# A change to a kernel

A Trainium2 kernel in raw Bass. Each change is traced through the code before it is run; then its result is given, and at the end why.

## The inputs

From the reference program:

~~~python
kernel_name = 'mk_conv_preact_d4_conv_nchw64_r2_c9aec5'
~~~

The reference program's inputs, by name, type and shape:

~~~text
x: float32 [4, 32, 96, 96]
L0_conv_w_qkv: float32 [96, 32]
L0_conv_rel_h: float32 [1, 14, 1, 4]
L0_conv_rel_w: float32 [1, 1, 14, 4]
L1_conv_W_ih: float32 [512, 32]
L1_conv_W_hh: float32 [512, 128]
L1_conv_b_ih: float32 [512]
L1_conv_b_hh: float32 [512]
L1_conv_W_lin: float32 [32, 128]
L1_conv_b_lin: float32 [32]
L2_conv_p_w: float32 [18, 32, 3, 3]
L2_conv_p_b: float32 [18]
L2_conv_m_w: float32 [9, 32, 3, 3]
L2_conv_m_b: float32 [9]
L2_conv_conv_w: float32 [32, 32, 3, 3]
L3_conv_M: float32 [8, 8]
~~~

## The kernel

This version passes the check below. Parts that the changes do not touch are left out, as marked.

~~~python
import itertools
from contextlib import ExitStack
import concourse.bass as bass
from concourse import mybir
F32 = mybir.dt.float32
BF16 = mybir.dt.bfloat16
I32 = mybir.dt.int32
U32 = mybir.dt.uint32
ALU = mybir.AluOpType
ACT = mybir.ActivationFunctionType
AX = mybir.AxisListType
P = 128
B, C, H, W = 4, 32, 96, 96
J = 4
R = H // J
HALO = 3
XR = R + 2 * HALO
GN_EPS = 1e-5
BLOCK = 8
WIN = BLOCK + 2 * HALO
HEADS = 4
D = C // HEADS
NB = 6
KEYS = WIN * WIN
HKEYS = KEYS // 2
HWIN = WIN // 2
QS = BLOCK * BLOCK
SCOLS = NB * BLOCK + 2 * HALO
NTERM = 6
ROWS = NTERM * 2 * D
NT = R // BLOCK
NG = 2 * NT
NU = NG * J
KR = 4
SLOTS = 3
PSLOTS = 4
K_TERMS = (slice(0, 3), slice(3, 5), slice(5, 6))
STORES = 6
HID = 128
CHUNKS = ((0, 8), (8, 24), (24, 48), (48, 96))
# ... lines 41 to 47 stand in the diff
NOFF = 2 * NTAP
NOUT = NOFF + NTAP
BLK = 32
# ... lines 51 to 57 stand in the diff
GUNITS = NCOL
NGRP = UNITS // GUNITS
# ... lines 60 to 71 stand in the diff
FIRST = 4
HALVES = ((0, FIRST), (FIRST, NPAIR))
USES = ((("q", 0), ("o", 0), ("o", 1)), (("k", 0), ("k", 1)), (("v", 0), ("v", 1)), (("v", 2),))
def use_at(G, b, s):
    if s >= len(USES[b]):
# ... lines 77 to 84 left out
def misc_order():
    order = []
    for G in range(2):
# ... lines 88 to 91 left out
    for U in range(NU):
        for s in range(3):
            if s == 2 and U + 2 < NU:
# ... lines 95 to 98 left out
MISC = misc_order()
NM = len(MISC)
MISC_NUMBER = {use: n for n, use in enumerate(MISC)}
def due_units():
    stages = [(6 + 3 * NU + W + PREP_POINTS, 0)]
    for p in range(1, B):
        stages += [(6 + 3 * NU, ATTENDED[p]), (W, STEPPED[p]), (PREP_POINTS, PREPARED[p])]
# ... lines 106 to 114 left out
def convolution_points(due):
    convolve_at, add_at = [], []
    for k in range(B * NGRP):
        at = first_point(due, GUNITS * (k + 1)) + 2
        if k % ADDS == 0 and k:
            at = max(at, add_at[-1] + 1)
        convolve_at.append(at)
        if k % ADDS == ADDS - 1:
# ... lines 123 to 129 stand in the diff
PREPARED = (0, 66, 138, 210)
SHARED = (213, 216, 230)
REST = (10, 58 + FLUSH)
DUE = due_units()
CONVOLVE_AT, ADD_AT = convolution_points(DUE)
def network(nc, x_in, l0, l1, l2, l3, out):
# ... lines 136 to 141 left out
    q_parts = nc.dram_tensor("q_parts", [2, P, NTERM, NB * 2 * QS], BF16, kind="Internal").ap()
    x_parts = nc.dram_tensor("x_parts", [P, 3, W, R], BF16, kind="Internal").ap()
    ctx = ExitStack()
    with ctx:
        def sb(name, shape, dt=F32, where=ctx):
            return where.enter_context(nc.sbuf_tensor(name, shape, dt))
# ... lines 148 to 157 left out
        hrows = sb("hrows", [P, 2, 2, 2, C])
# ... lines 159 to 162 left out
        wout = sb("wout", [P, NTAP, J * C])
        obias = sb("obias", [P, 1])
# ... lines 165 to 175 left out
        index = sb("index", [P, SLOTS2, CH, NTAP], I32)
        weight = sb("weight", [P, SLOTS2, CH, NTAP, 4])
        got = sb("got", [P, RING, NTAP, 4 * C])
        red = sb("red", [P, NTAP, 2 * C])
        samp = sb("samp", [P, NTAP, C])
        turned = sb("turned", [P, 2, NTAP, GN])
# ... lines 182 to 188 left out
        with ExitStack() as a0:
# ... lines 190 to 193 left out
            q32 = sb("q32", [P, NB, 2, QS], where=a0)
            qp = sb("qp", [P, 3, NB, 2, QS], BF16, where=a0)
            kst = sb("kst", [P, KR, 2, NB, KEYS], BF16, where=a0)
            qst = sb("qst", [P, KR, 2, NB, 2, QS], BF16, where=a0)
            v = sb("v", [HKEYS, 2, NB * 2, J, HEADS, D + 1], where=a0)
            pt = sb("pt", [HKEYS, PSLOTS, 2, 2, 2 * QS], where=a0)
            mx = sb("mx", [P, 2, 2, NB], where=a0)
            mparts = sb("mparts", [2 * NB, 2, 2, P], BF16, where=a0)
            osb = sb("osb", [P, J, BLOCK * NB * BLOCK], where=a0)
            sums_in = sb("sums_in", [P, 2, 2, BLOCK * NB * BLOCK // 2], where=a0)
        with ExitStack() as a1:
            xs = sb("xs", [P, J, W, R], BF16, where=a1)
# ... lines 206 to 208 left out
            gc = sb("gc", [HID, 2, W], where=a1)
# ... lines 210 to 212 left out
            ones = sb("ones", [96, 2 * W], BF16, where=a1)
            whh = sb("whh", [HID, 4 * HID], where=a1)
            wlin = sb("wlin", [HID, C], where=a1)
        with ExitStack() as a2:
            near = sb("near", [P, TROWS + 1, PADW + 1], where=a2)
            tab = sb("tab", [PADW, TROWS, J, 4 * C], where=a2)
            base = sb("base", [P, NCH, CH, NOFF], where=a2)
            cw = sb("cw", [P, NTAP, J * BLK], where=a2)
            ot = sb("ot", [P, CH * BLK], where=a2)
            raw = sb("raw", [P, CH, BLK], where=a2)
            pos = sb("pos", [P, CH, NOFF], where=a2)
            posi = sb("posi", [P, CH, NOFF], I32, where=a2)
            flo = sb("flo", [P, CH, NOFF], where=a2)
            gt = sb("gt", [P, CH, NOFF], where=a2)
            frac = sb("frac", [P, CH, NOFF], where=a2)
            rest = sb("rest", [P, CH, NOFF], where=a2)
            mask = sb("mask", [P, CH, NTAP], where=a2)
            mx0 = sb("mx0", [P, CH, NTAP], where=a2)
            mx1 = sb("mx1", [P, CH, NTAP], where=a2)
# ... lines 232 to 234 left out
        bank0 = ctx.enter_context(nc.psum_tensor("bank0", [P, 512], F32))
        gates_all = ctx.enter_context(nc.psum_tensor("gates", [P, 2048], F32))
        last = [ctx.enter_context(nc.psum_tensor(f"bank{i}", [P, 512], F32)) for i in range(5, 8)]
        bank = [bank0[:, :]] + [gates_all[:, 512 * i:512 * (i + 1)] for i in range(4)] + [b[:, :] for b in last]
        out_ps = [bank[0][:, ADDS * GN * i:ADDS * GN * (i + 1)] for i in range(2)]
        mean_ps = bank[0][:, 2 * ADDS * GN:2 * ADDS * GN + 1]
        var_ps = bank[0][:, 2 * ADDS * GN + 1:2 * ADDS * GN + 2]
        s_ps = bank[1:3]
# ... lines 243 to 248 stand in the diff
        turn_ps = bank[1:5]
        off_ps = bank[5:7]
        t_ps = bank[1:3]
        o_ps = bank[3:5]
        x_loaded = [[sem(f"x_loaded{p}{i}") for i in range(3)] for p in range(B)]
# ... lines 254 to 275 left out
        misc_done = sem("misc_done")
# ... lines 277 to 294 left out
        pv_read = sem("pv_read")
        sums_in_done = sem("sums_in_done")
# ... lines 297 to 306 left out
        bias_ones = sem("bias_ones")
        cell_zero = sem("cell_zero")
# ... lines 309 to 325 left out
        near_pads = sem("near_pads")
# ... lines 327 to 331 left out
        off_done = sem("off_done")
        off_out = sem("off_out")
# ... lines 334 to 354 left out
        def wait(eng, s, value):
            if value > 0:
                eng.wait_ge(s, value)
        def windows_of(strip_rows):
            (part, parts), (row, rows), (col, _) = strip_rows.ap
            return bass.AP(strip_rows.tensor, strip_rows.offset, [[part, parts], [BLOCK * col, NB], [row, rows], [col, WIN]])
# ... lines 361 to 364 left out
        def _(sp):
            def load_x(p):
                for i in range(3):
                    rows = slice((0, 11, 19)[i], (11, 19, XR)[i])
                    sp.dma_start(x[:, p, rows, :], x_in[p, :, rows, :]).then_inc(x_loaded[p][i], 16)
# ... lines 370 to 381 left out
            def stacks_free(p, G):
                for j in range(KR):
                    wait(sp, stacked[j], 32 * (NG * p + G - 1))
            def load_stack(p, U):
                G, j = U // J, U % J
                sp.wait_ge(parts_stored[G % 2], 16 * STORES * (NG // 2 * p + G // 2 + 1))
                wait(sp, st_done, NB * (NU * p + U - KR + 1))
# ... lines 389 to 392 left out
            def place_maxima(p, U):
                sp.wait_ge(m_split, 2 * (NU * p + U + 1))
                for i in range(2):
                    sp.dma_start(qst[ROWS + i:ROWS + i + 1, U % KR], mparts[0:2 * NB, U % 2, i, :]).then_inc(m_placed[U % KR], 16)
            def attention(p):
                wait(sp, tab_stored, 16 * len(TSTORES) * p)
# ... lines 399 to 409 left out
                for U in range(NU):
# ... lines 411 to 414 left out
                    if U + KR < NU:
                        load_stack(p, U + KR)
                    if U + 2 < NU:
# ... lines 418 to 435 left out
            def prepare(p):
                sp.wait_ge(lin_added, W // LIN * (p + 1))
                wait(sp, tab_stored, 16 * len(TSTORES) * p)
                sp.dma_start(base[:, :, :, :].rearrange("p m u n -> p (m u n)"), pix_base).then_inc(base_in, 16)
                sp.dma_start(cw[:, :, :].rearrange("p t o -> p (t o)"), conv_w).then_inc(taps_in, 16)
                sp.dma_start(x[C:P, p, HALO - 1, :], x[0:P - C, p, HALO + R - 1, :]).then_inc(halo_in, 16)
                sp.dma_start(x[0:P - C, p, HALO + R, :], x[C:P, p, HALO, :]).then_inc(halo_in, 16)
                rows_of = tables[p].rearrange("(r s j) k -> s r (j k)", s=PADW, j=J)
                for a, b, low, high in TSTORES:
# ... lines 445 to 454 left out
            for dst, src in ((hrows[:, :, :, :, :].rearrange("p b k s c -> p (b k s c)"), head_rows),
                             (blin[:, :], b_lin), (wout[:, :, :].rearrange("p t o -> p (t o)"), out_w), (obias[:, :], out_bias)):
# ... lines 457 to 468 left out
        def _(pool):
            n = 0
            def then(ins):
                nonlocal n
                ins.then_inc(pool_step, 1)
# ... lines 474 to 495 left out
            for p in range(B):
                pool.wait_ge(tab_stored, 16 * len(TSTORES) * (p + 1))
                for u in range(UNITS):
                    uu = UNITS * p + u
                    chunk = uu // CH
                    if u % CH == 0:
                        pool.wait_ge(index_ready, chunk + 1)
                    wait(pool, reduced, uu - RING + 1)
                    pool.sem_inc(pool_passed, 1)
                    for n in range(NTAP):
                        at = index[:, chunk % SLOTS2, u % CH, n:n + 1].bitcast(U32)
# ... lines 507 to 510 left out
        def _(act):
# ... lines 512 to 517 left out
            def normalise():
                nonlocal gn_count
                act.wait_ge(gn_var, gn_count + 1)
                act.activation(std[:, :], var_ps, ACT.Sqrt, bias=eps[:, :]).then_inc(gn_std, 1)
                gn_count += 1
                act.wait_ge(gn_ready, gn_count)
            def attention(p):
                def windows(G):
                    act.wait_ge(strip_ready, NG * p + G + 1)
                    if G > 0:
                        act.wait_ge(misc_done, NM * p + MISC_NUMBER["v", G - 1, 2] + 1)
                    elif p > 0:
                        act.wait_ge(misc_done, NM * (p - 1) + MISC_NUMBER["v", NG - 1, 2] + 1)
                    act.activation(xwin[:, :, :].rearrange("p b (i j) -> p b i j", j=WIN), windows_of(strip[:, G % 2]),
                                   ACT.Copy).then_inc(win_ready, 1)
                def read_q(G):
                    GG = NG * p + G
                    act.wait_ge(misc_done, NM * p + MISC_NUMBER["q", G, 0] + 1)
                    wait(act, q_split, GG)
                    for slot in range(2):
                        act.activation(q32[:, :, slot, :].rearrange("p k (i j) -> p k i j", j=BLOCK),
                                       misc_ps[:, 0:NB * QS].rearrange("p (i k j) -> p k i j", k=NB, j=BLOCK),
                                       ACT.Copy, scale=hmask[:, slot:slot + 1]).then_inc(q32_ready, 1)
                def cast_q(G, i):
                    GG = NG * p + G
                    if i == 0:
                        wait(act, parts_stored[(GG - 1) % 2], 16 * STORES * ((GG - 1) // 2 + 1))
# ... lines 545 to 547 left out
                    act.activation(qp[:, i], q32[:, :, :, :], ACT.Copy).then_inc(q_cast, 1)
                def cast_k(G, i):
                    GG = NG * p + G
                    if i == 0:
                        wait(act, parts_stored[(GG - 1) % 2], 16 * STORES * ((GG - 1) // 2 + 1))
# ... lines 553 to 555 left out
                    act.activation(kp[:, i], k32[:, :, :], ACT.Copy).then_inc(k_cast, 1)
                def read_v(G, i):
                    act.wait_ge(misc_done, NM * p + MISC_NUMBER["v", G, i] + 1)
                    if NG * p + G >= 2:
                        act.wait_ge(pv_done, NB * (NU * p + J * (G - 1)))
                    act.activation(v[:, G % 2, 4 * i:4 * i + 4, :, :, 0:D].rearrange("p t b h d -> p t (b h) d"),
                                   misc_ps[0:HKEYS, :].rearrange("p (t m d) -> p t m d", t=4, d=D), ACT.Copy).then_inc(v_ready, 1)
                def read_o(G, i):
# ... lines 564 to 570 stand in the diff
                    wait(act, pv_done, n - PSLOTS + 1)
                    act.activation(pt[:, n % PSLOTS].rearrange("p a c n -> p (a c n)"), st_ps[n % SLOTS][0:HKEYS, :],
                                   ACT.Exp).then_inc(exp_done, 1)
                normalise()
                act.activation(v[:, :, :, :, :, D:D + 1].rearrange("p l t b h d -> p (l t b h) d"),
                               ident[0:HKEYS, 0:1].unsqueeze(1).to_broadcast([HKEYS, 2 * NB * 2 * J * HEADS, 1]), ACT.Copy,
                               scale=0.0, bias=1.0).then_inc(ones_set, 1)
# ... lines 578 to 590 left out
                for U in range(NU):
# ... lines 592 to 615 left out
            def lstm(p):
                def cast_part(k, i):
# ... lines 618 to 623 left out
                    act.activation(part[:, i, 0:T], xn[:, 0:T], ACT.Copy).then_inc(part_cast, 1)
# ... lines 625 to 630 left out
                for t in range(W):
# ... lines 632 to 636 left out
                    act.activation(gc[:, 0, :], gate[1][:, h:h + W], ACT.Tanh).then_inc(g_act, 1)
# ... lines 638 to 642 left out
                    act.activation(tcell[:, :], gc[:, 1, :], ACT.Tanh).then_inc(tanh_done, 1)
# ... lines 644 to 646 left out
            def prepare(p):
                def near_rows(a, b):
                    act.activation(near[:, a:b, 1:1 + W], x[:, p, HALO - 1 + a:HALO - 1 + b, :], ACT.Identity,
                                   bias=shift[:, p % 2, 2:3], scale=rstd[:, p % 2, 2:3]).then_inc(near_ready, 1)
                def low(i):
                    rows = [r for r in TURNS[i] if r < TROWS]
                    if i % 2 == 0 or i not in HIGH_AT:
                        act.wait_ge(tab_turned, len(TURNS) * p + i + 1)
                    else:
                        act.wait_ge(tab_high, (len(TURNS) - 1) * p + HIGH_AT[i])
                    act.activation(tab[:, rows[0]:rows[-1] + 1, :, 0:2 * C],
                                   turn_ps[i % 4][0:PADW, 0:2 * P * len(rows)].rearrange("p (r j k) -> p r j k", j=J, k=2 * C),
                                   ACT.Copy).then_inc(tab_low, 1)
# ... lines 660 to 682 stand in the diff
                    low(i)
                for m in range(NCH):
                    offsets(m)
                    masks(m)
            def transform(p):
                def normed(r):
                    n = NT * p + r
                    wait(act, row_turned, n - 1)
                    rows = x[:, p, HALO + BS * r:HALO + BS * (r + 1), :].rearrange("p h (c w) -> p c h w", w=PAIR)
                    act.activation(xr[:, r % 2].rearrange("p c (h w) -> p c h w", w=PAIR), rows, ACT.Identity,
                                   bias=shift[:, p % 2, 3:4], scale=rstd[:, p % 2, 3:4]).then_inc(row_normed, 1)
                def evacuate(r):
                    n = NT * p + r
                    act.wait_ge(row_turned, n + 1)
                    wait(act, row_multiplied, n - 1)
                    for i, (a, b) in enumerate(HALVES):
                        act.activation(xt[:, r % 2, a:b, :], t_ps[i][:, 0:P * (b - a)].rearrange("p (c n) -> p c n", n=P),
                                       ACT.Copy).then_inc(turned_out, 1)
                normalise()
                act.wait_ge(tab_stored, 16 * len(TSTORES) * B)
# ... lines 703 to 713 left out
        def _(dve):
# ... lines 715 to 740 left out
            def record(p, kind, k, pixels):
                nonlocal records_made
                to = conv_stats[:, p, 6 * k:6 * k + 6] if kind == 3 else stats[:, p % 2, kind, 6 * k:6 * k + 6]
                dve.bn_stats(to, pixels).then_inc(stats_done, 1)
                records_made += 1
            def unit(uu):
                slot, chunk = uu % RING, uu // CH % SLOTS2
                k, i = uu // GUNITS, uu % GUNITS
                dve.wait_ge(gathered[slot], 16 * NTAP * (uu // RING + 1))
                corners = got[:, slot, :, :].rearrange("p n (k c) -> p (n k) c", c=C)
                w = weight[:, chunk, uu % CH].rearrange("p n k -> p (n k)").unsqueeze(2).to_broadcast([P, NTAP * 4, C])
                dve.tensor_tensor(corners, corners, w, ALU.mult).then_inc(weighted, 1)
                dve.wait_ge(weighted, uu + 1)
                dve.tensor_tensor(red[:, :, :], got[:, slot, :, 0:2 * C], got[:, slot, :, 2 * C:4 * C], ALU.add).then_inc(reduced, 1)
                dve.wait_ge(reduced, uu + 1)
                wait(dve, samp_turned, uu)
                dve.tensor_tensor(samp[:, :, :], red[:, :, 0:C], red[:, :, C:2 * C], ALU.add).then_inc(summed, 1)
                dve.wait_ge(summed, uu + 1)
                if i == 0:
                    wait(dve, convolved, k - 1)
                dve.transpose(turned[:, k % 2, :, BLK * i:BLK * (i + 1)], samp[:, :, :]).then_inc(samp_turned, 1)
            def add_rows(n):
                p, k = n // NADD, n % NADD
                dve.wait_ge(convolved, ADDS * (n + 1))
                rows = image(p)[:, ADDS * k:ADDS * (k + 1), :].rearrange("p h w -> p (h w)")
                dve.tensor_tensor(rows, out_ps[n % 2], rows, ALU.add).then_inc(rows_added, 1)
                dve.wait_ge(rows_added, n + 1)
                record(p, 3, k, rows)
            def point():
                nonlocal point_count, units_done, adds_done
                i = point_count
                point_count += 1
                while units_done < DUE[i]:
                    unit(units_done)
                    units_done += 1
                while adds_done < B * NADD and ADD_AT[adds_done] <= i:
                    add_rows(adds_done)
                    adds_done += 1
            def points(n):
                for i in range(n):
                    point()
            def attention(p):
                def load_strip(G):
                    GG = NG * p + G
                    if GG >= 2:
                        of_p, of_G = (p, G - 2) if G >= 2 else (p - 1, NG + G - 2)
                        dve.wait_ge(win_ready, GG - 1)
                        dve.wait_ge(misc_done, NM * of_p + MISC_NUMBER["q", of_G, 0] + 1)
                        dve.wait_ge(misc_done, NM * of_p + MISC_NUMBER["k", of_G, 1] + 1)
                    to, of = (slice(HALO, SCOLS), slice(0, SCOLS - HALO)) if G % 2 == 0 else \
                             (slice(0, SCOLS - HALO), slice(W - (SCOLS - HALO), W))
                    t = G // 2
                    dve.tensor_scalar(strip[:, G % 2, :, to], x[:, p, BLOCK * t:BLOCK * t + WIN, of], rstd[:, p % 2, 0:1],
                                      shift[:, p % 2, 0:1], ALU.mult, ALU.add).then_inc(strip_ready, 1)
                def read_k(G, i):
                    GG = NG * p + G
                    dve.wait_ge(misc_done, NM * p + MISC_NUMBER["k", G, i] + 1)
                    if i == 0:
                        wait(dve, k_split, GG)
                    half = slice(HKEYS * i, HKEYS * (i + 1))
                    dve.tensor_tensor(k32[:, :, half].rearrange("p b (i j) -> p b i j", j=WIN),
                                      windows_of(misc_ps[:, 0:HWIN * SCOLS].rearrange("p (i j) -> p i j", j=SCOLS)),
                                      relb[:, half].rearrange("p (i j) -> p i j", j=WIN).unsqueeze(1).to_broadcast([P, NB, HWIN, WIN]),
# ... lines 804 to 820 left out
                def row_max(U, j):
                    f = NB * (NU * p + U) + j
# ... lines 823 to 825 left out
                def split_max(U):
                    UU = NU * p + U
                    dve.wait_ge(misc_done, NM * p + MISC_NUMBER["max", U, 0] + 1)
                    if UU >= 2:
                        dve.wait_ge(m_placed[(U - 2) % KR], 32 * ((UU - 2) // KR + 1))
                    src = misc_ps[0:2 * NB, 0:P]
# ... lines 832 to 835 left out
                def read_sums(U):
                    UU = NU * p + U
                    dve.wait_ge(pv_done, NB * (UU + 1))
                    if U >= J:
                        dve.wait_ge(misc_done, NM * p + MISC_NUMBER["o", U // J - 1, 1] + 1)
                    elif p > 0:
                        dve.wait_ge(misc_done, NM * (p - 1) + MISC_NUMBER["o", NG - 1, 1] + 1)
                    dve.tensor_copy(osb[:, U % J, :], pv_ps[:, 0:NB * QS]).then_inc(pv_read, 1)
                def add_attention(G, i):
                    n = 2 * (NG * p + G) + i
                    dve.wait_ge(sums_in_done, n + 1)
                    dve.reciprocal(sums_in[:, i, 1, :], sums_in[:, i, 1, :]).then_inc(recip_done, 1)
                    dve.wait_ge(recip_done, n + 1)
                    dve.tensor_tensor(sums_in[:, i, 0, :], sums_in[:, i, 0, :], sums_in[:, i, 1, :], ALU.mult).then_inc(quot_done, 1)
                    dve.wait_ge(quot_done, n + 1)
                    top = BLOCK * (G // 2)
                    rows = image(p)[:, top:top + BLOCK, NB * BLOCK * (G % 2):NB * BLOCK * (G % 2 + 1)].rearrange(
                        "p i (t b j) -> p t b i j", b=2, j=BLOCK)[:, :, i]
                    dve.tensor_tensor(rows, sums_in[:, i, 0, :].rearrange("p (t i j) -> p t i j", i=BLOCK, j=BLOCK), rows,
                                      ALU.add).then_inc(x_added, 1)
                    if G % 2 == 1 and i == 1:
                        dve.wait_ge(x_added, n + 1)
                        for k in range(2):
                            half = top + BLOCK // 2 * k
                            record(p, 1, 2 * (G // 2) + k, image(p)[:, half:half + BLOCK // 2, :].rearrange("p h w -> p (h w)"))
                if p == 0:
                    dve.memset(pv_ps[:, :], 0.0).then_inc(pv_zero, 1)
                wait(dve, tab_stored, 16 * len(TSTORES) * p)
# ... lines 864 to 868 left out
                point()
# ... lines 870 to 884 left out
                point()
# ... lines 886 to 892 left out
                point()
                for j in range(NB):
                    row_max(0, j)
                point()
# ... lines 897 to 899 left out
                point()
# ... lines 901 to 903 left out
                point()
                for U in range(NU):
                    G, b = U // J, U % J
                    for s in range(3):
# ... lines 908 to 910 left out
                        ahead = U + 2 + s // 2
                        if ahead < NU:
                            for k in range(2):
                                row_max(ahead, (2 * s + 2 + k) % NB)
# ... lines 915 to 923 stand in the diff
                                rest_q(G + 2)
                            if (b, s) == (2, 1):
                                split_q(G + 2)
                            if (b, s) == (3, 0):
# ... lines 928 to 930 left out
                        point()
# ... lines 932 to 936 left out
            def lstm(p):
                def columns(k):
# ... lines 939 to 952 left out
                def add_linear(g):
# ... lines 954 to 956 left out
                    dve.scalar_tensor_tensor(out=cols, in0=lin_ps.rearrange("p (t f) -> p f t", f=R), scalar=blin[:, 0:1],
                                             in1=cols, op0=ALU.add, op1=ALU.add).then_inc(lin_added, 1)
                    if g % 2 == 1:
                        dve.wait_ge(lin_added, n + 1)
# ... lines 961 to 970 stand in the diff
                if p == 0:
                    dve.wait_ge(later_in, 16 * 4)
                for t in range(W):
                    tt = W * p + t
                    dve.wait_ge(f_act, tt + 1)
                    dve.tensor_tensor(prod[:, 1, :], sig[:, 0, :], gc[:, 1, :], ALU.mult).then_inc(prods_done, 1)
                    dve.wait_ge(g_act, tt + 1)
                    dve.wait_ge(i_act, tt + 1)
                    dve.tensor_tensor(prod[:, 0, :], sig[:, 1, :], gc[:, 0, :], ALU.mult).then_inc(prods_done, 1)
                    dve.wait_ge(prods_done, 2 * (tt + 1))
                    dve.tensor_tensor(gc[:, 1, :], prod[:, 0, :], prod[:, 1, :], ALU.add).then_inc(cell_done, 1)
# ... lines 982 to 986 left out
                    for k, at in ((2, 1), (3, 9)):
                        if t == at:
                            columns(k)
                        if t == at + 2:
                            rest_part(k)
# ... lines 992 to 997 stand in the diff
                    rows = [r for r in TURNS[i] if r >= 1]
                    if i % 2 == 0:
                        dve.wait_ge(tab_low, len(TURNS) * p + i + 1)
                    else:
                        dve.wait_ge(tab_turned, len(TURNS) * p + i + 1)
                    dve.tensor_copy(tab[:, rows[0] - 1:rows[-1], :, 2 * C:4 * C],
                                    turn_ps[i % 4][0:PADW, 0:2 * P * len(rows)].rearrange("p (r j k) -> p r j k", j=J, k=2 * C)).then_inc(
                                        tab_high, 1)
                combine(p, 2, 6)
                dve.tensor_scalar(x[0:C, p, HALO - 1, :], x[0:C, p, HALO - 1, :], 0.0, mean[0:C, p % 2, 2:3],
# ... lines 1008 to 1015 stand in the diff
                    if n % 4 == 3:
# ... lines 1017 to 1023 stand in the diff
                n = NCH * p + m
                k = n * MATH
                assert units_done >= CH * (n - SLOTS2 + 1)
                def then(ins):
                    nonlocal k
                    ins.then_inc(chain, 1)
                    k += 1
                    dve.wait_ge(chain, k)
# ... lines 1032 to 1038 stand in the diff
                dve.transpose(raw[:, :, :].rearrange("p u o -> p (u o)"), ot[:, :]).then_inc(raw_done, 1)
                dve.wait_ge(raw_done, n + 1)
                then(dve.tensor_tensor(pos[:, :, :], raw[:, :, 0:NOFF], base[:, m], ALU.add))
                then(dve.tensor_scalar(pos[:, :, :], pos[:, :, :], 0.0, float(PADW - 1), ALU.max, ALU.min))
                then(dve.tensor_copy(posi[:, :, :], pos[:, :, :]))
# ... lines 1044 to 1048 left out
                then(dve.tensor_scalar(part_of, rows, float(R), None, ALU.is_ge))
                for j in range(2, J):
                    then(dve.scalar_tensor_tensor(out=part_of, in0=rows, scalar=float(R * j), in1=part_of, op0=ALU.is_ge, op1=ALU.add))
                then(dve.scalar_tensor_tensor(out=flat, in0=rows, scalar=float(PADW), in1=cols, op0=ALU.mult, op1=ALU.add))
                then(dve.tensor_scalar(flat, flat, float(J), None, ALU.mult))
                dve.scalar_tensor_tensor(out=index[:, n % SLOTS2], in0=part_of, scalar=float(1 - R * PADW * J), in1=flat,
                                         op0=ALU.mult, op1=ALU.add).then_inc(index_ready, 1)
                dve.wait_ge(mask_done, n + 1)
                then(dve.tensor_tensor(mx0[:, :, :], mask[:, :, :], rest[:, :, 0:NTAP], ALU.mult))
                then(dve.tensor_tensor(mx1[:, :, :], mask[:, :, :], frac[:, :, 0:NTAP], ALU.mult))
                for q, (mxq, fy) in enumerate(((mx0, rest), (mx0, frac), (mx1, rest), (mx1, frac))):
                    dve.tensor_tensor(weight[:, n % SLOTS2, :, :, q], mxq[:, :, :], fy[:, :, NTAP:NOFF], ALU.mult).then_inc(chain, 1)
# ... lines 1061 to 1064 left out
            def transform(p):
                def add(r):
                    n = NT * p + r
                    dve.wait_ge(row_multiplied, n + 1)
                    for i, (a, b) in enumerate(HALVES):
                        rows = image(p)[:, BS * r:BS * (r + 1), PAIR * a:PAIR * b].rearrange("p h (c w) -> p c h w", w=PAIR)
                        dve.wait_ge(row_normed, n + 1)
                        dve.tensor_tensor(rows, o_ps[i][:, 0:P * (b - a)].rearrange("p (c h w) -> p c h w", h=BS, w=PAIR), rows,
                                          ALU.add).then_inc(row_added, 1)
                combine(p, 3, NADD)
                for r in range(NT):
                    add(r)
                    if p < B - 1:
                        point()
                if p < B - 1:
                    point()
# ... lines 1081 to 1091 left out
        def _(pe):
# ... lines 1093 to 1103 left out
            def convolve(k):
                n = k // ADDS
                pe.wait_ge(samp_turned, GUNITS * (k + 1))
                if k % ADDS == 0:
                    wait(pe, rows_added, n)
                at = GN * (k % ADDS)
                for tap in range(NTAP):
                    mm = pe.matmul(out_ps[n % 2][:, at:at + GN], wout[:, tap, :], turned[:, k % 2, tap, :], start=(tap == 0), stop=(tap == NTAP - 1))
                mm.then_inc(convolved, 1)
            def point():
                nonlocal point_count, groups_done
                i = point_count
                point_count += 1
                while groups_done < B * NGRP and CONVOLVE_AT[groups_done] <= i:
                    convolve(groups_done)
                    groups_done += 1
            def points(n):
                for i in range(n):
                    point()
            def attention(p):
                def misc_free(n):
                    if n == 0:
                        wait(pe, sums_in_done, 2 * NG * p)
                        return
                    kind, of, i = MISC[n - 1]
                    if kind == "k":
                        pe.wait_ge(k32_ready, 2 * (NG * p + of) + i + 1)
                    if kind == "q":
                        pe.wait_ge(q32_ready, 2 * (NG * p + of) + 2)
                    if kind == "v":
                        pe.wait_ge(v_ready, 3 * (NG * p + of) + i + 1)
                    if kind == "o":
# ... lines 1136 to 1141 stand in the diff
                    if kind == "v":
                        pe.wait_ge(win_ready, GG + 1)
                        for t in range(4):
                            blk, chunk = (4 * i + t) // 2, t % 2
                            mm = pe.matmul(misc_ps[0:HKEYS, P * t:P * (t + 1)], xwin[:, blk, HKEYS * chunk:HKEYS * (chunk + 1)],
                                           wv[:, :], start=True, stop=True)
                    elif kind == "o":
# ... lines 1149 to 1161 stand in the diff
                    else:
                        pe.wait_ge(strip_ready, GG + 1)
                        mm = pe.matmul(misc_ps[:, 0:NB * QS], wq[:, :], strip[:, G % 2, HALO:HALO + BLOCK, HALO:HALO + NB * BLOCK],
                                       start=True, stop=True)
                    mm.then_inc(misc_done, 1)
                def maxima(U):
                    misc_free(MISC_NUMBER["max", U, 0])
                    pe.wait_ge(s_read, NB * (NU * p + U + 1))
                    pe.transpose(misc_ps[0:2 * NB, 0:P], mx[:, U % 2].rearrange("p a k -> p (a k)"), ident[:, :]).then_inc(misc_done, 1)
                def fill(U, j):
                    UU = NU * p + U
# ... lines 1173 to 1175 left out
                    wait(pe, s_read, f - 1)
                    for k in range(2):
                        blk = 2 * (j % 3) + k
                        mm = pe.matmul(s_ps[j % 2][:, KEYS * k:KEYS * (k + 1)],
                                       qst[0:ROWS, U % KR, j // 3, blk].rearrange("p s q -> p (s q)"),
                                       kst[0:ROWS, U % KR, j // 3, blk, :], start=True, stop=True)
                    mm.then_inc(s_filled, 1)
                def turned_scores(U, blk):
                    UU = NU * p + U
# ... lines 1185 to 1187 left out
                    wait(pe, exp_done, n - SLOTS + 1)
                    for pair in range(2):
                        for chunk in range(2):
                            at = P * (2 * pair + chunk)
                            mm = pe.matmul(st_ps[n % SLOTS][0:HKEYS, at:at + P],
                                           kst[0:ROWS + 2, U % KR, pair, blk, HKEYS * chunk:HKEYS * (chunk + 1)],
                                           qst[0:ROWS + 2, U % KR, pair, blk].rearrange("p s q -> p (s q)"), start=True, stop=True)
                    mm.then_inc(st_done, 1)
                def sums(U, s):
                    UU = NU * p + U
                    G, j = U // J, U % J
                    n = NB * UU + 2 * s
                    if s == 0:
                        pe.wait_ge(v_ready, 3 * (NG * p + G) + 3)
                        wait(pe, pv_read, UU)
                    pe.wait_ge(exp_done, n + 2)
                    for chunk in range(2):
                        for k in range(2):
                            for pair in range(2):
                                at = C * (2 * k + pair)
                                mm = pe.matmul(pv_ps[at:at + 2 * (D + 1), 2 * QS * s:2 * QS * (s + 1)],
                                               v[:, G % 2, 2 * (2 * s + k) + chunk, j, 2 * pair:2 * pair + 2, :].rearrange("p h d -> p (h d)"),
                                               pt[:, (n + k) % PSLOTS, pair, chunk, :], start=(chunk == 0), stop=(chunk == 1))
                            if chunk == 1:
                                mm.then_inc(pv_done, 1)
                point()
                combine()
                pe.wait_ge(edges_zero, 2 * (p + 1))
                for G in range(2):
                    for i in range(2):
                        project("k", G, i)
                    project("q", G, 0)
                    if G == 0:
                        for i in range(3):
                            project("v", 0, i)
                    point()
                pe.wait_ge(ones_in, 16 * (p + 1))
                pe.wait_ge(ones_set, p + 1)
                for U in range(3):
# ... lines 1227 to 1230 left out
                    point()
                for blk in range(2):
                    turned_scores(0, blk)
                for U in range(NU):
                    G, b = U // J, U % J
                    for s in range(3):
                        point()
                        ahead = U + 2 + s // 2
                        if ahead < NU:
                            for k in range(2):
                                fill(ahead, (2 * s + 2 + k) % NB)
                        for k in range(2):
                            if s < 2:
                                turned_scores(U, 2 * (s + 1) + k)
                            elif U + 1 < NU:
                                turned_scores(U + 1, k)
                        if s == 2 and U + 2 < NU:
                            maxima(U + 2)
                        if s > 0:
                            sums(U, s)
                        use = use_at(G, b, s)
                        if use:
# ... lines 1253 to 1260 stand in the diff
                        if first <= begin < last:
                            pe.wait_ge(xs_in[k], 64 * (p + 1))
                    xin = xs[:, :, first:last, :].rearrange("p j t f -> p t j f")
                    for n in gates:
                        w = slice(HID * GATE_OF[n], HID * (GATE_OF[n] + 1))
# ... lines 1266 to 1269 left out
                        mm = pe.matmul(pre, bw[0:96, w], ones[0:96, 0:W * (last - first)], start=False, stop=(first == 0), skip_group_check=True)
                        if first == 0:
                            mm.then_inc((f_done, g_done, i_done, o_done)[n], 1)
# ... lines 1273 to 1279 left out
                        pe.wait_ge(o_act, W * p + t + 1)
                        inputs(t + 1, min(t + 3, W), (2, 3))
                def recurrence(t):
                    pe.wait_ge(hid_done, W * p + t)
                    for n in range(4):
# ... lines 1285 to 1291 stand in the diff
                def linear(g):
                    wait(pe, lin_added, W // LIN * p + g)
                    at = LIN * g % HIST
                    for j in range(J):
                        mm = pe.matmul(lin_ps[C * j:C * (j + 1), :], wlin[:, :], hist[:, at:at + LIN, R * j:R * (j + 1)], start=True, stop=True)
                    mm.then_inc(lin_done, 1)
# ... lines 1298 to 1300 left out
                    pe.wait_ge(later_in, 16 * 4)
                pe.wait_ge(bias_ones, p + 1)
                pe.wait_ge(steps_in, 32 * (p + 1))
                inputs(0, 2, (0, 1))
                inputs(0, 1, (2, 3))
# ... lines 1306 to 1316 stand in the diff
            def prepare(p):
                def turn(i):
                    pe.wait_ge(near_ready, 5 * p + min(i // 4 + 1, 3) if i < 12 else 5 * p + i - 8)
                    if i >= 4:
                        pe.wait_ge(tab_low, len(TURNS) * p + i - 3)
                        pe.wait_ge(tab_high, (len(TURNS) - 1) * p + HIGH_AT[i - 4])
                    for n, r in enumerate(TURNS[i]):
                        dst = turn_ps[i % 4][0:PADW, 2 * P * n:2 * P * (n + 1)].rearrange("p (j s c) -> p s j c", j=J, c=C)
                        for s in range(2):
                            mm = pe.transpose(dst[:, s], near[:, r, s:s + PADW], ident[:, :])
                    mm.then_inc(tab_turned, 1)
                def offsets(m):
# ... lines 1329 to 1342 stand in the diff
                    if i % 4 == 3:
                        point()
                point()
                for m in range(NCH):
# ... lines 1347 to 1349 left out
            def transform(p):
                def turn(r):
                    n = NT * p + r
                    pe.wait_ge(row_normed, n + 1)
                    wait(pe, turned_out, 2 * n)
                    for c in range(NPAIR):
                        i = c // FIRST
                        mm = pe.transpose(t_ps[i][:, P * (c - FIRST * i):P * (c - FIRST * i + 1)], xr[:, r % 2, c, :], ident[:, :])
                    mm.then_inc(row_turned, 1)
                def multiply(r):
                    n = NT * p + r
                    pe.wait_ge(turned_out, 2 * n + 2)
                    wait(pe, row_added, 2 * n)
                    for c in range(NPAIR):
                        i = c // FIRST
                        mm = pe.matmul(o_ps[i][:, P * (c - FIRST * i):P * (c - FIRST * i + 1)], xt[:, r % 2, c, :], kron[:, :],
                                       start=True, stop=True)
                    mm.then_inc(row_multiplied, 1)
                combine()
                turn(0)
                for r in range(NT):
# ... lines 1371 to 1373 left out
                    if p < B - 1:
                        point()
                if p < B - 1:
                    point()
# ... lines 1378 to 1389 left out
def kernel(**inputs):
# ... lines 1391 to 1420 left out
    arrays["ones_rows"] = np.ones((2, KR * 2 * NB * KEYS), mybir.dt.np(BF16))
# ... lines 1422 to 1424 left out
    def bias_rows(b):
        rows = np.zeros((96, 4 * HID), np.float32)
        rows[0] = rows[32] = rows[64] = b
        return rows
# ... lines 1429 to 1431 left out
    conv_w = np.zeros((C, NTAP, BLK), np.float32)
    conv_w[:, :, 0:NOUT] = np.concatenate([a["L2_conv_p_w"], a["L2_conv_m_w"]]).transpose(1, 2, 3, 0).reshape(C, NTAP, NOUT)
    bias = np.zeros((J, BLK), np.float32)
    bias[:, 0:NOUT] = np.concatenate([a["L2_conv_p_b"], a["L2_conv_m_b"]])
    tap = np.arange(NTAP)
    base = np.zeros((P, R, NCOL, 2, NTAP), np.float32)
    base[:, :, :, 0, :] = 1 + (R * (p // BLK))[:, None, None, None] + np.arange(R)[:, None, None] + (tap // 3 - 1)
    base[:, :, :, 1, :] = 1 + (p % BLK)[:, None, None, None] + BLK * np.arange(NCOL)[:, None] + (tap % 3 - 1)
    out_w = a["L2_conv_conv_w"].transpose(1, 2, 3, 0).reshape(C, NTAP, C)
    l2 = [put("conv_w", diagonal(conv_w)), put("out_bias", bias.reshape(P, 1)), put("pix_base", base.reshape(P, -1)),
# ... lines 1442 to 1454 left out
~~~

## The check

Each version is built for the chip and then run in the instruction-level simulator with its race detector on. The run must end, and the outputs must be finite and agree with the reference within bounds. A version can fail by a data race, a semaphore race, a deadlock, NaN or inf, wrong values, a read of memory that it has not written, or a refusal by the build. The simulator fills memory that was never written with NaN and refuses most reads of bytes that still belong to an earlier tile.

## Change 1, to the kernel above

~~~diff
--- before.py
+++ after.py
@@ -41,7 +41,7 @@
 CHUNK = max(b - a for a, b in CHUNKS)
 LIN = 8
 GATE_OF = (1, 2, 0, 3)
-WARM = 10
+WARM = 4
 HIST = 16
 NTAP = 9
 PADW = W + 2
@@ -51,7 +51,7 @@
 NCOL = W // BLK
 TROWS = R + 2
 TABLE = TROWS * PADW * J
-MROWS = 8
+MROWS = 4
 CH = MROWS * NCOL
 NCH = R // MROWS
 UNITS = R * NCOL
@@ -60,12 +60,12 @@
 GN = GUNITS * BLK
 ADDS = 2
 NADD = NGRP // ADDS
-SLOTS2 = 4
+SLOTS2 = 8
 RING = 6
 TURNS = [(r, r + 1) for r in range(1, R + 2, 2)] + [(0,)]
 HIGH_ORDER = [i + 1 - 2 * (i % 2) for i in range(len(TURNS) - 2)] + [len(TURNS) - 2]
 HIGH_AT = {i: n + 1 for n, i in enumerate(HIGH_ORDER)}
-TSTORES = ((1, 9, 4, 6), (9, 17, 8, 10), (17, 24, 12, 12), (24, 26, 13, 13), (0, 1, 14, 13))
+TSTORES = ((1, 4, 2, 2), (4, 9, 4, 6), (9, 17, 8, 10), (17, 24, 12, 12), (24, 26, 13, 13), (0, 1, 14, 13))
 BS = 8
 PAIR = 2 * BS
 NPAIR = W // PAIR
@@ -123,7 +123,7 @@
             add_at.append(at + 2)
     return convolve_at, add_at
 TABLE_POINTS = 4
-PREP_POINTS = TABLE_POINTS + 2 * NCH
+PREP_POINTS = TABLE_POINTS + NCH
 FLUSH = 8
 ATTENDED = (0, 28, 95, 167)
 STEPPED = (0, 59, 127, 199)
@@ -243,6 +243,7 @@
         st_ps = bank[3:6]
         pv_ps = bank[6]
         misc_ps = bank[7]
+        last_ps = (bank[7], bank[1])
         gate = [bank[1 + n][:, 0:2 * W] for n in range(4)]
         warm_ps = bank[7][:, 0:2 * W]
         lin_ps = bank[5][:, 0:LIN * R]
@@ -564,7 +565,8 @@
                     GG = NG * p + G
                     act.wait_ge(misc_done, NM * p + MISC_NUMBER["o", G, i] + 1)
                     wait(act, x_added, 2 * (GG - 1) + i + 1)
-                    act.activation(sums_in[:, i].rearrange("p k n -> p (k n)"), misc_ps[:, 0:NB * QS], ACT.Copy).then_inc(sums_in_done, 1)
+                    rows = last_ps[i] if G == NG - 1 else misc_ps
+                    act.activation(sums_in[:, i].rearrange("p k n -> p (k n)"), rows[:, 0:NB * QS], ACT.Copy).then_inc(sums_in_done, 1)
                 def exps(U, blk):
                     n = NB * (NU * p + U) + blk
                     act.wait_ge(st_done, n + 1)
@@ -660,23 +662,21 @@
                 def offsets(m):
                     n = NCH * p + m
                     wait(act, raw_done, n)
-                    for half in range(2):
-                        act.wait_ge(off_done, 2 * n + half + 1)
-                        ins = act.activation(ot[:, CH // 2 * BLK * half:CH // 2 * BLK * (half + 1)], off_ps[half][:, 0:CH // 2 * BLK],
-                                             ACT.Identity, bias=obias[:, 0:1])
-                        ins.then_inc(off_out, 1)
+                    act.wait_ge(off_done, n + 1)
+                    act.activation(ot[:, :], off_ps[m % 2][:, 0:CH * BLK], ACT.Identity, bias=obias[:, 0:1]).then_inc(off_out, 1)
                 def masks(m):
                     n = NCH * p + m
                     act.wait_ge(raw_done, n + 1)
                     wait(act, chain, MATH * n)
                     act.activation(mask[:, :, :], raw[:, :, NOFF:NOUT], ACT.Sigmoid).then_inc(mask_done, 1)
                 normalise()
-                act.wait_ge(near_pads, 4 * (p + 1))
+                act.wait_ge(near_pads, 4 * p + 2)
                 wait(act, tab_stored, 16 * len(TSTORES) * p)
                 for a in range(1, R, 8):
                     near_rows(a, a + 8)
                 for i in range(len(TURNS)):
                     if i == 4:
+                        act.wait_ge(near_pads, 4 * (p + 1))
                         act.wait_ge(halo_in, 32 * (p + 1))
                         near_rows(R + 1, R + 3)
                         near_rows(0, 1)
@@ -915,9 +915,9 @@
                         if s == 2 and U + 2 < NU:
                             split_max(U + 2)
                         if G >= 1:
-                            if (b, s) == (1, 0):
+                            if (b, s) == (1, 2):
                                 add_attention(G - 1, 0)
-                            if (b, s) == (1, 2):
+                            if (b, s) == (2, 0):
                                 add_attention(G - 1, 1)
                         if G + 2 < NG:
                             if (b, s) == (1, 1):
@@ -961,10 +961,11 @@
                         k = g // 2
                         record(p, 2, k, image(p)[:, :, 2 * LIN * k:2 * LIN * (k + 1)])
                 combine(p, 1, 6)
-                dve.memset(ones[:, :], 1.0).then_inc(bias_ones, 1)
-                dve.memset(gc[:, 1, :], 0.0).then_inc(cell_zero, 1)
                 for k in range(2):
                     columns(k)
+                    if k == 0:
+                        dve.memset(ones[:, :], 1.0).then_inc(bias_ones, 1)
+                        dve.memset(gc[:, 1, :], 0.0).then_inc(cell_zero, 1)
                     rest_part(k)
                     last_part(k)
                 dve.wait_ge(cell_zero, p + 1)
@@ -992,6 +993,8 @@
                         if t == at + 4:
                             last_part(k)
                     point()
+                dve.memset(near[:, :, 0:1], 0.0).then_inc(near_pads, 1)
+                dve.memset(near[:, :, 1 + W:PADW + 1], 0.0).then_inc(near_pads, 1)
                 add_linear(W // LIN - 1)
             def prepare(p):
                 def high(i):
@@ -1008,8 +1011,6 @@
                                   ALU.mult, ALU.add).then_inc(near_pads, 1)
                 dve.tensor_scalar(x[P - C:P, p, HALO + R:HALO + R + 2, :], x[P - C:P, p, HALO + R:HALO + R + 2, :], 0.0,
                                   mean[P - C:P, p % 2, 2:3], ALU.mult, ALU.add).then_inc(near_pads, 1)
-                dve.memset(near[:, :, 0:1], 0.0).then_inc(near_pads, 1)
-                dve.memset(near[:, :, 1 + W:PADW + 1], 0.0).then_inc(near_pads, 1)
                 wait(dve, tab_stored, 16 * len(TSTORES) * p)
                 for n, i in enumerate(HIGH_ORDER):
                     high(i)
@@ -1017,7 +1018,6 @@
                         point()
                 point()
                 for m in range(NCH):
-                    point()
                     pixel_math(p, m)
                     point()
             def pixel_math(p, m):
@@ -1032,7 +1032,7 @@
                 rows, cols = flo[:, :, 0:NTAP], flo[:, :, NTAP:NOFF]
                 part_of = gt[:, :, 0:NTAP]
                 flat = gt[:, :, NTAP:NOFF]
-                dve.wait_ge(off_out, 2 * n + 2)
+                dve.wait_ge(off_out, n + 1)
                 if m == 0:
                     dve.wait_ge(base_in, 16 * (p + 1))
                 wait(dve, mask_done, n)
@@ -1136,6 +1136,15 @@
                         pe.wait_ge(sums_in_done, 2 * (NG * p + of) + i + 1)
                     if kind == "max":
                         pe.wait_ge(m_split, 2 * (NU * p + of) + 2)
+                def out_rows(to, i, columns):
+                    N = BLOCK * NB * BLOCK // 2
+                    for k in range(2):
+                        for slot in range(2):
+                            for j in columns:
+                                mm = pe.matmul(to[C * j:C * (j + 1), N * k:N * (k + 1)], hrows[:, i, k, slot, :],
+                                               osb[:, j, :].rearrange("p (t s q) -> p s t q", s=2, q=QS)[:, slot],
+                                               start=(slot == 0), stop=(slot == 1))
+                    return mm
                 def project(kind, G, i):
                     GG = NG * p + G
                     misc_free(MISC_NUMBER[kind, G, i])
@@ -1149,13 +1158,7 @@
                         if p == 0 and G == 0:
                             pe.wait_ge(later_in, 16 * 4)
                         pe.wait_ge(pv_read, NU * p + J * (G + 1))
-                        N = BLOCK * NB * BLOCK // 2
-                        for k in range(2):
-                            for slot in range(2):
-                                for j in range(J):
-                                    mm = pe.matmul(misc_ps[C * j:C * (j + 1), N * k:N * (k + 1)], hrows[:, i, k, slot, :],
-                                                   osb[:, j, :].rearrange("p (t s q) -> p s t q", s=2, q=QS)[:, slot],
-                                                   start=(slot == 0), stop=(slot == 1))
+                        mm = out_rows(misc_ps, i, range(J))
                     elif kind == "k":
                         pe.wait_ge(strip_ready, GG + 1)
                         mm = pe.matmul(misc_ps[:, 0:HWIN * SCOLS], wk[:, :], strip[:, G % 2, HWIN * i:HWIN * (i + 1), :], start=True, stop=True)
@@ -1253,8 +1256,14 @@
                             project(*use)
                         if s == 0:
                             sums(U, 0)
+                        if U == NU - 1 and s < 2:
+                            if s == 0:
+                                misc_free(MISC_NUMBER["o", NG - 1, 0])
+                                pe.wait_ge(pv_read, NU * (p + 1) - 1)
+                            out_rows(last_ps[s], s, range(J - 1))
+                pe.wait_ge(pv_read, NU * (p + 1))
                 for i in range(2):
-                    project("o", NG - 1, i)
+                    out_rows(last_ps[i], i, range(J - 1, J)).then_inc(misc_done, 1)
             def lstm(p):
                 def inputs(first, last, gates):
                     for k, (begin, _) in enumerate(CHUNKS):
@@ -1285,7 +1294,7 @@
                         h = W * ((t + n // 2) % 2)
                         pe.matmul(gate[n][:, h:h + W], whh[:, HID * GATE_OF[n]:HID * (GATE_OF[n] + 1)], hist[:, (t - 1) % HIST, :],
                                   start=False, stop=True, skip_group_check=True).then_inc((f_done, g_done, i_done, o_done)[n], 1)
-                def keep_warm(t):
+                def keep_warm():
                     for i in range(WARM):
                         pe.matmul(warm_ps, wa[:, HID * (i % 4):HID * (i % 4 + 1)], xs[:, :, 0:2, :].rearrange("p j t f -> p t j f"),
                                   start=True, stop=True)
@@ -1306,11 +1315,13 @@
                 for t in range(W):
                     if t > 0:
                         recurrence(t)
+                    if p == 0:
+                        keep_warm()
                     inputs_ahead(t)
                     if t % LIN == 0 and t > 0:
                         linear(t // LIN - 1)
                     elif p == 0:
-                        keep_warm(t)
+                        keep_warm()
                     point()
                 pe.wait_ge(hid_done, W * (p + 1))
                 linear(W // LIN - 1)
@@ -1329,14 +1340,13 @@
                     n = NCH * p + m
                     if m == 0:
                         pe.wait_ge(taps_in, 16 * (p + 1))
-                    for half in range(2):
-                        wait(pe, off_out, 2 * (n - 1) + half + 1)
-                        for tap in range(NTAP):
-                            top = MROWS * m + MROWS // 2 * half + tap // 3
-                            mm = pe.matmul(off_ps[half][:, 0:CH // 2 * BLK], cw[:, tap, :],
-                                           near[:, top:top + MROWS // 2, tap % 3:tap % 3 + W], start=(tap == 0), stop=(tap == NTAP - 1))
-                        mm.then_inc(off_done, 1)
-                        point()
+                    wait(pe, off_out, n - 1)
+                    for tap in range(NTAP):
+                        top = MROWS * m + tap // 3
+                        mm = pe.matmul(off_ps[m % 2][:, 0:CH * BLK], cw[:, tap, :],
+                                       near[:, top:top + MROWS, tap % 3:tap % 3 + W], start=(tap == 0), stop=(tap == NTAP - 1))
+                    mm.then_inc(off_done, 1)
+                    point()
                 combine()
                 for i in range(len(TURNS)):
                     turn(i)
~~~

### Trace

1. The hunks in order.
 - `WARM` 10→4: fewer dummy matmuls on bank 7.
 - `MROWS` 8→4: `CH`=12, `NCH`=6; `ot`, `raw`, `pos` and similar halve.
 - `SLOTS2` 4→8: `index`, `weight`. `TSTORES` becomes six stores of `tab`.
 - `PREP_POINTS` = 4+6 = 10.
 - `last_ps` = banks 7 and 1; `read_o` takes its source from it when `G == NG - 1`.
 - ACT `offsets`: one evacuation per chunk from banks 5/6. `near_pads` waits split into `4 * p + 2` and `4 * (p + 1)`.
 - `add_attention` moves to (1,2) and (2,0).
 - `ones` and `gc` memsets move after `columns(0)`.
 - The two pad memsets of `near` move from `prepare` to the end of DVE `lstm`.
 - One DVE point per chunk; `off_out` wait is `n + 1`.
 - `out_rows` is factored out and partly issued early in the last unit.
 - `keep_warm` is called a second time per step when `p == 0`.
 - PE `offsets`: one group per chunk.

2. Chunk sizes. `CH * BLK` is 384 fp32 columns, inside one 512-column bank. PE waits `off_out >= n - 1` before writing `off_ps[m % 2]`; with `NCH`=6 even, n and m have equal parity, so chunk n-2 has left that bank. ACT waits `off_done >= n + 1` and `raw_done >= n` before refilling `ot`. DVE waits `off_out >= n + 1`. The three counts agree.

3. Slots. The assertion is `units_done >= 12 * (n - 7)`. At the last chunk of p=1, n=11 needs 48 and `STEPPED[1]` is 59; n=17 needs 120 against 127; n=23 needs 192 against 199. `index` and `weight` hold 8*12=96 entries, as 4*24 did. Closed as far as the due list's hidden lines follow those constants.

4. Points. `len(TURNS)`=14: PE has points at i=3,7,11 plus one, so 4; DVE has n=3,7,11 plus one, also 4. Six chunks give one each on both engines. The total of 10 equals `PREP_POINTS`.

5. `TSTORES`. Store (1,4,2,2) covers rows 1..3. `low(0)` and `low(1)` write rows 1..4. `HIGH_ORDER` starts 1,0, so two highs write rows 0..3. Complete. Rows 4..8 keep counts 4 and 6, covering rows 1..8 and 0..11. All printed `tab_stored` waits scale with `len(TSTORES)`. The store lines themselves are left out.

6. `last_ps`. Is bank 1 free when `out_rows(last_ps[1], ...)` starts at U=NU-1? It was `s_ps[0]`; `maxima(NU-1)`, at U=NU-3, waits `s_read >= NB * NU * (p+1)`, so every score has been read. Bank 7 gets `misc_free`. `pv_read >= NU*(p+1)-1` covers `osb` columns 0..2; column 3 follows `NU*(p+1)`. Each j writes its own 32-partition quadrant, and within each k its slot 0 starts and slot 1 accumulates; the Trainium skill's PSUM page gives clearing per bank and quadrant, so a later j=3 does not disturb j=0..2. The next writer of bank 1 is `inputs` in `lstm`, behind `bias_ones`, which DVE raises after `combine(p, 1, 6)`, hence after the last `add_attention` waited `sums_in_done`. Closed.

7. The later `add_attention`. ACT waits `x_added` of the previous group before refilling `sums_in[:, i]`. That group's additions finish at (2,0), well before the next group's sums. Closed.

8. `ones` and `gc` memsets are later than before but still precede the `bias_ones` wait and the `cell_zero` wait. Closed.

9. `near_pads`. ACT waits 4p+2; the first two increments are now the two memsets, issued before the two `tensor_scalar` on the same queue. `near_rows(a, a + 8)` for a=1,9,17 reads x rows HALO..HALO+R-1, not the halo rows, and the full count is waited for at i == 4. Counts are right.

10. Which bytes do the moved memsets touch? `xs` is the first tensor printed under `with ExitStack() as a1`, and `near` the first under `a2`, with nothing allocated between the scopes; the scopes close one after the other, so both start at the same address. `xs` is 4*96*24*2 = 18432 bytes per partition; `near` is 27*99*4 = 10692 bytes. So `near` lies wholly on `xs`. `near[:, :, 0:1]` writes bytes 396r..396r+3; r=0 gives bytes 0..3.

11. Are all reads of `xs` ordered before that? For p ≥ 1 the last `inputs` reads precede `recurrence(95)` on PE, and DVE at t=95 waits `f_act`, fed by `f_done` of that recurrence. The TensorE page states that matmuls complete in program order, so these reads close.

12. For p=0, at t=95 PE runs `recurrence(95)`, then `keep_warm()`, `inputs_ahead(95)`, and, as 95 % 8 = 7, the `elif p == 0:` branch, `keep_warm()` again. Each reads `xs[:, :, 0:2, :]`: for j=0 that is bytes 0..95 of every partition. This includes bytes 0..3.
 j=1 starts at 4608, which is row 11 offset 252, and j=2 at 9216, row 23 offset 108: data columns, no clash. The j=0 overlap is enough.

13. Does anything order these eight matmuls before the memset? `keep_warm` has no `then_inc`. DVE's chain at t=95 runs from `f_act`, `g_act`, `i_act` and what follows the cell, all derived from `recurrence(95)`, issued before `keep_warm`. `point()` at p=0 has nothing due, as the first stage in `due_units` is `(6 + 3 * NU + W + PREP_POINTS, 0)`. The next PE increment after `keep_warm` is `lin_done` of `linear(W // LIN - 1)`, itself waiting `hid_done >= W`.
 DVE meets that `lin_done` only in `add_linear(W // LIN - 1)`, which now stands after the memsets. In the old place, in `prepare`, the memsets came after it. Hidden lines in the DVE step cannot wait on a PE increment after this `keep_warm` other than `linear(11)`, whose wait visibly follows.

14. In time the warm matmuls probably finish before the cell arithmetic ends, so values would likely survive: their product on bank 7 is unused anyway. A race detector concerned with ordering still sees PE reads of bytes 0..3 and a DVE write with no path between them.

15. Weighing: chunk counts, slots, stores and last-unit banks close. The one fault is the moved `dve.memset(near[:, :, 0:1], 0.0)` against p=0's trailing `keep_warm` reads of `xs`, in shared SBUF. It depends on no schedule, only on the missing edge, and is met in the first image. The forecast is a data race.

Verdict before the run: it fails with a data race (chance of passing: 13 in 100).

### Result

The version failed with a data race.

~~~text
RaceCondition: Single-core race (core 0)
WRITE(near) without proper synchronization with prior op READ(xs) which is PE instruction #3480, but this WRITE is only synchronized with PE instructions through #3472.
Prior Instruction I-31949 :  PE Matmult out=[dt.float32@bank7_set:[[512, 128], [1, 192]]] in=[dt.bfloat16@xs_set:[[9216, 128], [24, 2], [2304, 4], [1, 24]], dt.bfloat16@wa_set+384:[[512, 128], [1, 128]]] start_tensor_calc=True stop_tensor_calc=True tile_size=(128, 128) tile_position=(0, 0) 
Current Instruction I-18260 : DVE Memset out=[dt.float32@near_set:[[2673, 128], [99, 27]]] mode=Const constant=0  update:S[near_pads]++1
~~~

## Trying a fix

Steps 12 and 13 found it: READ(xs) #3480, with `wa` offset 384, fits i=3 of the second `keep_warm()`; the eight warm matmuls span #3473 to #3480, beyond the DVE's #3472. Both `near` memsets must follow the `lin_done` wait, likely inside `add_linear(W // LIN - 1)`.

~~~diff
--- before.py
+++ after.py
@@ -994,7 +994,7 @@
                             last_part(k)
                     point()
+                add_linear(W // LIN - 1)
                 dve.memset(near[:, :, 0:1], 0.0).then_inc(near_pads, 1)
                 dve.memset(near[:, :, 1 + W:PADW + 1], 0.0).then_inc(near_pads, 1)
-                add_linear(W // LIN - 1)
             def prepare(p):
                 def high(i):
~~~

`linear(W // LIN - 1)` follows both `keep_warm()` calls on PE, so its `lin_done` covers their reads once `add_linear` has waited for it. The memsets still precede the two halo `tensor_scalar` increments, so `4 * p + 2` keeps its meaning. PE needs no `near_pads` before that linear, so no wait cycle appears. The left-out wait in `add_linear` and a race behind the first one in later phases remain the risks; a pass is likely. Chance of passing: 84 in 100.

The patched version passed the check.

The pass confirms that `add_linear(W // LIN - 1)` carries the wait, which the try could only infer from left-out lines; the chip was not tried. The patch cures the fault. "Both `near` memsets must follow" is false: columns 97 and 98 miss every byte that `keep_warm` reads, so the second memset waits needlessly. Its overlap with that linear is given up. An awaited increment on the last warm matmul would also do.

## Why change 1 failed

The rule is the message's: a write needs an ordered path after every earlier read of its bytes, whichever tensor names them. A matmul without an increment is covered here only by a later PE increment that DVE waits for, directly or through another engine.

The kernel before the change also warmed at t=95, but its pad memsets stood in `prepare`, behind `add_linear(W // LIN - 1)`.

On a chip (not run) no wrong value is expected from this race: no printed line uses `warm_ps`' product, the memset's zeros are unaffected, and `xs` is not needed again for image 0.

The trace in hindsight. The forecast of a data race was right. Steps 12 and 13 decided it, and the patched version's pass bears them out.

Step 1 is false in "called a second time per step when `p == 0`": because of the `elif`, steps t=8, 16, ..., 88 (11 of 96) have one call, and the other 85 have two. Step 13 is false in "whose wait visibly follows": the wait inside `add_linear` is in left-out lines; only the call is printed. Steps 3, 5, 11 and 13 also lean on left-out lines, step 11 on the body of `inputs_ahead`.

To carry over. When a write is moved earlier onto SBUF that an earlier scope's tensor shared, list every earlier access to the bytes it writes, dummy matmuls without an increment included, and find the ordered path to the write that covers each of them.
